# A change to a kernel

A Trainium2 kernel in raw Bass. Each change is traced through the code before it is run; then its result is given, and at the end why.

## The inputs

From the reference program:

~~~python
kernel_name = 'mk_flamingo_gated_d4_seqx_r4_c07a69'
~~~

The reference program's inputs, by name, type and shape:

~~~text
x: float32 [32, 112, 256]
ctx_1024: float32 [32, 375, 256]
mask_BxS2_bk0: bool [32, 375]
mask_BxSxS2_fk0: float32 [32, 112, 375]
mask_BxS2_bf1: bool [32, 375]
mask_BxSxS2_ik1: int32 [32, 112, 375]
g_xattn: float32 [4]
g_ffn: float32 [4]
L0_xattn_Wq: float32 [256, 256]
L0_xattn_bq: float32 [256]
L0_xattn_Wk: float32 [256, 256]
L0_xattn_bk: float32 [256]
L0_xattn_Wo: float32 [256, 256]
L0_xattn_bo: float32 [256]
L0_ffn_Wr: float32 [256, 8]
L0_ffn_norm_w: float32 [8, 256]
L0_ffn_Wg: float32 [8, 256, 512]
L0_ffn_Wu: float32 [8, 256, 512]
L0_ffn_Wd: float32 [8, 512, 256]
L0_ffn_f_norm: float32 [256]
L0_ffn_fWg: float32 [256, 128]
L0_ffn_fWu: float32 [256, 128]
L0_ffn_fWd: float32 [128, 256]
L1_ffn_ew: float32 [6, 3]
L1_ffn_act_w: float32 [6]
L1_ffn_We: float32 [20, 256, 256]
L1_ffn_be: float32 [20, 256]
L1_ffn_Wq: float32 [6, 256, 256]
L1_ffn_Wk: float32 [6, 256, 256]
L1_ffn_Wv: float32 [6, 256, 256]
L1_ffn_Wo: float32 [6, 256, 256]
L1_ffn_ln_g: float32 [256]
L1_ffn_ln_b: float32 [256]
L2_xattn_Wq: float32 [256, 256]
L2_xattn_bq: float32 [256]
L2_xattn_Wk: float32 [256, 256]
L2_xattn_bk: float32 [256]
L2_xattn_Wv: float32 [256, 256]
L2_xattn_bv: float32 [256]
L2_xattn_Wo: float32 [256, 256]
L2_xattn_bo: float32 [256]
L2_ffn_ternary_weight: int32 [256, 256]
L2_ffn_bias: float32 [256]
L2_ffn_act_scale: float32 []
L3_xattn_gamma: float32 [256]
L3_xattn_beta: float32 [256]
L3_ffn_router_w: float32 [8, 256]
L3_ffn_router_b: float32 [8]
L3_ffn_expert_weights: float32 [8, 256, 256]
~~~

## The kernel

This version passes the check below. Parts that the changes do not touch are left out, as marked.

~~~python
import concourse.bass as bass
from concourse import mybir
from itertools import count as counter
F32 = mybir.dt.float32
U32 = mybir.dt.uint32
I32 = mybir.dt.int32
U8 = mybir.dt.uint8
ALU = mybir.AluOpType
ACT = mybir.ActivationFunctionType
AX = mybir.AxisListType
B, S, D, L = 32, 112, 256, 375
P = 128
DC = D // P
KC = 3
KR = L // KC
NB = 8
ITERS = B // NB
BODY = 2 * NB
LN_EPS = 1e-5
BIG = 3e38
class Fields:
    pass
SERIAL = counter()
def sem(nc, name):
    return nc.alloc_semaphore(f"{name}_{next(SERIAL)}")
def sb(nc, name, shape, dtype):
    return nc.alloc_sbuf_tensor(f"{name}_{next(SERIAL)}", shape, dtype)
def batch(t, b):
    return t[:, bass.ds(b, 1), :].rearrange("p a d -> p (a d)")
def pipeline(count, stages):
    for t in range(count + max(lag for _, lag in stages)):
        for stage, lag in stages:
            if 0 <= t - lag < count:
                stage(t - lag)
def row(v):
    return v.rearrange("(a n) -> a n", a=1)
def column(v):
    return v.rearrange("(c p) -> p c", p=P)
def finish(k):
    with k.nc.Block() as block:
# ... lines 41 to 146 stand in the diff
    with nc.cleanup_on_exit():
        w = Fields()
        w.pad = sb(nc, "pad", [S, B * L], U8)
        w.a0 = sb(nc, "a0", [P, DC, D], F32)
        w.wo_t = sb(nc, "wo_t", [P, DC, D], F32)
        w.c0 = sb(nc, "c0", [P, DC], F32)
        w.wqk = sb(nc, "wqk", [P, DC], F32)
        w.bqbk = sb(nc, "bqbk", [S, 1], F32)
        w.gbo = sb(nc, "gbo", [S, D], F32)
        w.ctx_t = sb(nc, "ctx_t", [P, CT, DC, L], F32)
        w.wo_loaded = sem(nc, "wo_loaded")
        w.ctx_t_loaded = [sem(nc, f"ctx_t{j}_loaded") for j in range(CT)]
        stats = w.stats = sb(nc, "stats", [S, B, 6], F32)
        mean_var = w.mean_var = sb(nc, "mean_var", [S, B, 2], F32)
        var_eps = w.var_eps = sb(nc, "var_eps", [S, B], F32)
        rstd = w.rstd = sb(nc, "rstd", [S, B], F32)
        xn = w.xn = sb(nc, "xn", [S, XR, D], F32)
# ... lines 164 to 167 left out
        add = sb(nc, "add", [S, 2, L], F32)
# ... lines 169 to 174 left out
        XNT, Q, SCORE, PT, ATT, OUT = 0, 1, 2, 4, 5, 6
        QBK = 500
        GROUP = 4
        fill = k.queue.rearrange("(n p r) d -> n p (r d)", n=k.zero_dmas, p=P)
        names = ("stats_done mean_done eps_added rstd_done normed bias_added xn_transposed xn_t_copied q_done q_copied qbk_copied mask_copied masks_done "
# ... lines 180 to 194 stand in the diff
                    if j == 2 * CT:
                        for t, src in ((m.f_norm[:, :], (k.inputs["L0_ffn_f_norm"])), (m.fwg[:, :, :], k.inputs["L0_ffn_fWg"]),
                                       (m.fwu[:, :, :], k.inputs["L0_ffn_fWu"]), (m.fwd[:, :], k.inputs["L0_ffn_fWd"]),
                                       (m.wr[:, :, :], k.inputs["L0_ffn_Wr"])):
                            sp.dma_start(t, src).then_inc(m.s["shared_loaded"], 16)
                    if 2 * CT < j <= 2 * CT + E:
                        sp.dma_start(m.norm[:, j - 2 * CT - 1, :], (k.inputs["L0_ffn_norm_w"][j - 2 * CT - 1])).then_inc(m.s["norms_loaded"], 16)
                    if j == CT:
                        sp.dma_start(k.x_sb[:, BODY:B, :], k.inputs["x"][:, BODY:B, :]).then_inc(k.x_rest_loaded, 16)
                    else:
                        sp.dma_start(fill[j - CT - 1], k.zeros[:, :]).then_inc(k.queue_zeroed, 16)
                for n in range(B - CT - 1, B):
                    sp.dma_start(fill[n], k.zeros[:, :]).then_inc(k.queue_zeroed, 16)
# ... lines 208 to 210 left out
            def _(pool):
                def norm_scale(g):
                    cut = slice(g * GROUP, (g + 1) * GROUP)
                    pool.wait_ge(s["mean_done"], (g + 1) * GROUP)
                    pool.tensor_scalar(var_eps[:, cut], mean_var[:, cut, 1], LN_EPS, None, ALU.add).then_inc(s["eps_added"], 1)
                    pool.wait_ge(s["eps_added"], g + 1)
                    pool.tensor_tensor(rstd[:, cut], var_eps[:, cut], k.neg_half[0:S, 0:GROUP], ALU.pow).then_inc(s["rstd_done"], 1)
# ... lines 218 to 223 stand in the diff
                    pool.wait_ge(s["mask_copied"], j + 1)
                    pool.wait_ge(s["qbk_copied"], j + 1)
                    if j >= 2:
                        pool.wait_ge(s["logits_done"], j - 1)
# ... lines 228 to 238 stand in the diff
                    if j % GROUP == 2 and j // GROUP + 2 < B // GROUP:
                        norm_scale(j // GROUP + 2)
                    if j == 4:
                        pool.iota(m.iota_i[:, :], pattern=[[1, E]], base=0, channel_multiplier=0).then_inc(m.s["iota_ready"], 1)
                        pool.iota(m.base_i[:, :], pattern=[[CAPACITY, E]], base=0, channel_multiplier=0).then_inc(m.s["iota_ready"], 1)
                    add_bias(j)
                    if j + 1 < B:
                        masks(j + 1)
# ... lines 247 to 251 left out
            def _(dve):
                def statistics(j):
                    if GROUP <= j < 2 * NB and j % 2 == 0:
                        dve.wait_ge(k.x_loaded[j // 2], 16)
                    if j == 2 * NB:
                        dve.wait_ge(k.x_rest_loaded, 16)
                    dve.bn_stats(stats[:, j, :], batch(k.x_sb, j)).then_inc(s["stats_done"], 1)
                    dve.wait_ge(s["stats_done"], j + 1)
                    dve.bn_aggr(mean_var[:, j, :], stats[:, j, :]).then_inc(s["mean_done"], 1)
                def norm(j):
                    dve.wait_ge(s["rstd_done"], j // GROUP + 1)
                    dve.wait_ge(s["mean_done"], j + 1)
                    if j >= XR:
                        dve.wait_ge(s["xn_transposed"], j - XR + 1)
                    dve.tensor_scalar(xn[:, j % XR, :], batch(k.x_sb, j), mean_var[:, j, 0:1], rstd[:, j:j + 1], ALU.subtract, ALU.mult).then_inc(s["normed"], 1)
                def copy_qbk(j):
                    dve.wait_ge(s["q_copied"], j + 1)
                    dve.tensor_scalar(qbk[:, j:j + 1], k.ps[0:S, Q, QBK:QBK + 1], w.bqbk[:, :], None, ALU.add).then_inc(s["qbk_copied"], 1)
# ... lines 270 to 277 left out
                def row_gain(j):
# ... lines 279 to 282 left out
                    dve.tensor_scalar(gain[:, cut], gain[:, cut], k.tg[0:S, 0:1], None, ALU.mult).then_inc(s["gain_done"], 1)
                def residual(j):
                    x = batch(k.x_sb, j)
# ... lines 286 to 289 left out
                def out_statistics(j):
                    dve.wait_ge(s["residual_done"], j + 1)
                    dve.bn_stats(m.stats[:, j, :], batch(k.x_sb, j)).then_inc(m.s["stats_done"], 1)
# ... lines 293 to 306 stand in the diff
                        mask_scores(j)
                    if 0 <= j - LAG + 1 < B:
                        row_gain(j - LAG + 1)
                    if j + XR < B:
                        norm(j + XR)
                    for i in range(2 * GROUP if j == 0 else j + AHEAD, min(j + AHEAD + 1, B)):
                        statistics(i)
# ... lines 314 to 330 left out
            def _(act):
# ... lines 332 to 334 left out
                    if j >= 2:
                        act.wait_ge(s["q_done"], j - 1)
                    act.activation(xn_t[:, u, :, :], k.ps[:, XNT, 0:DC * S].rearrange("p (c q) -> p c q", c=DC), ACT.Copy).then_inc(s["xn_t_copied"], 1)
# ... lines 338 to 343 stand in the diff
                        ins = act.activation(q_t[:, u, a, :], k.ps[:, Q, a * S:(a + 1) * S], ACT.Identity, bias=w.c0[:, a:a + 1])
                    ins.then_inc(s["q_copied"], 1)
                def exp(j):
# ... lines 347 to 359 left out
                    if j >= 2:
                        act.wait_ge(s["out_done"], j - 1)
                    act.activation(att_t[:, u, :, :], k.ps[:, ATT, 0:DC * S].rearrange("p (c q) -> p c q", c=DC), ACT.Copy).then_inc(s["att_copied"], 1)
# ... lines 363 to 374 stand in the diff
                        copy_q(j + 1)
                    if 0 <= j - 2 < B:
                        copy_probs_t(j - 2)
# ... lines 378 to 388 left out
            def _(pe):
                def transpose_xn(j):
                    pe.wait_ge(s["normed"], j + 1)
                    if j:
                        pe.wait_ge(s["xn_t_copied"], j)
                    for c in range(DC):
                        mm = pe.transpose(k.ps[:, XNT, c * S:(c + 1) * S], xn[:, j % XR, c * P:(c + 1) * P], k.ident[0:S, 0:S])
                    mm.then_inc(s["xn_transposed"], 1)
                def project_q(j):
                    u = j % 2
                    pe.wait_ge(s["xn_t_copied"], j + 1)
# ... lines 400 to 405 stand in the diff
                    for c in range(DC):
                        mm = pe.matmul(k.ps[0:S, Q, QBK:QBK + 1], xn_t[:, u, c, :], w.wqk[:, c:c + 1], start=c == 0, stop=c == DC - 1)
                    mm.then_inc(s["q_done"], 1)
                def scores(j):
                    u = j % 2
                    pe.wait_ge(s["q_copied"], j + 1)
                    pe.wait_ge(w.ctx_t_loaded[j % CT], 16 * (j // CT + 1))
                    if j >= 2:
                        pe.wait_ge(s["logits_done"], j - 1)
                    for c in range(DC):
                        mm = pe.matmul(k.ps[0:S, SCORE + u, 0:L], q_t[:, u, c, :], w.ctx_t[:, j % CT, c, :], start=c == 0, stop=c == DC - 1)
# ... lines 417 to 425 left out
                def attend(j):
                    u = j % 2
                    if j < NB:
                        pe.wait_ge(k.ctx_first[j], 16)
# ... lines 430 to 434 left out
                    for a in range(DC):
                        for r in range(KC):
                            mm = pe.matmul(k.ps[:, ATT, a * S:(a + 1) * S], k.ctx_sb[0:KR, j % NB, r, a * P:(a + 1) * P], probs_t[:, u, r, :],
                                           start=r == 0, stop=r == KC - 1)
                    mm.then_inc(s["att_done"], 1)
                def project_out(j):
                    u = j % 2
                    pe.wait_ge(s["att_copied"], j + 1)
                    if j == 0:
                        pe.wait_ge(w.wo_loaded, 16)
                    if j >= 2:
                        pe.wait_ge(s["residual_done"], j - 1)
# ... lines 447 to 452 stand in the diff
                for j in range(B + LAG):
                    if j + 2 < B:
# ... lines 455 to 468 left out
def routed_statistics(k, r, dve, j):
    dve.bn_stats(r.stats[:, j, :], batch(k.x_sb, j)).then_inc(r.stats_done, 1)
    if j not in ROUTES:
        dve.wait_ge(r.stats_done, j)
        dve.bn_aggr(r.mean_var[:, j - 1, :], r.stats[:, j - 1, :]).then_inc(r.mean_done, 1)
def last_routed_mean(k, r, dve, j):
    dve.wait_ge(r.stats_done, j + 1)
    dve.bn_aggr(r.mean_var[:, j, :], r.stats[:, j, :]).then_inc(r.mean_done, 1)
def routed_scales(k, r, pool, g):
    cut = slice(ROUTES[g], ROUTES[g + 1])
    pool.wait_ge(r.mean_done, ROUTES[g + 1])
    pool.tensor_scalar(r.var_eps[:, cut], r.mean_var[:, cut, 1], LN_EPS, None, ALU.add).then_inc(r.eps_added, 1)
    pool.wait_ge(r.eps_added, g + 1)
    pool.tensor_tensor(r.rstd[:, cut], r.var_eps[:, cut], k.neg_half[0:S, 0:ROUTES[g + 1] - ROUTES[g]], ALU.pow).then_inc(r.rstd_done, 1)
def routed_storage(k, r):
# ... lines 484 to 489 left out
    r.stats = sb(nc, "stats", [S, B, 6], F32)
    r.mean_var = sb(nc, "mean_var", [S, B, 2], F32)
    r.var_eps = sb(nc, "var_eps", [S, B], F32)
    r.rstd = sb(nc, "rstd", [S, B], F32)
    r.stats_done = sem(nc, "stats_done")
    r.mean_done = sem(nc, "mean_done")
    r.eps_added = sem(nc, "eps_added")
    r.rstd_done = sem(nc, "rstd_done")
# ... lines 498 to 501 left out
def masked_storage(k, e):
    nc = k.nc
    e.stats = sb(nc, "stats", [S, B, 6], F32)
    e.mean_var = sb(nc, "mean_var", [S, B, 2], F32)
    e.var_eps = sb(nc, "var_eps", [S, B], F32)
    e.rstd = sb(nc, "rstd", [S, B], F32)
    names = "stats_done mean_done eps_added rstd_done"
    e.s = {n: sem(nc, n) for n in names.split()}
def masked_scale(k, e, pool, g):
    cut = slice(4 * g, 4 * (g + 1))
    pool.wait_ge(e.s["mean_done"], 4 * (g + 1))
    pool.tensor_scalar(e.var_eps[:, cut], e.mean_var[:, cut, 1], LN_EPS, None, ALU.add).then_inc(e.s["eps_added"], 1)
    pool.wait_ge(e.s["eps_added"], g + 1)
    pool.tensor_tensor(e.rstd[:, cut], e.var_eps[:, cut], k.neg_half[0:S, 0:4], ALU.pow).then_inc(e.s["rstd_done"], 1)
def masked_statistics(k, e, dve, j):
    dve.bn_stats(e.stats[:, j, :], batch(k.x_sb, j)).then_inc(e.s["stats_done"], 1)
    dve.wait_ge(e.s["stats_done"], j + 1)
    dve.bn_aggr(e.mean_var[:, j, :], e.stats[:, j, :]).then_inc(e.s["mean_done"], 1)
def masked_attention(k, r, e):
# ... lines 521 to 524 left out
    CT, MR, LAG, XR, AHEAD = 4, 3, 3, 4, 10
    mask_dram = k.inputs["mask_BxSxS2_ik1"]
    with nc.cleanup_on_exit():
        mask_in = sb(nc, "mask_in", [S, MR, 2, L], I32)
        ctx_t = sb(nc, "ctx_t", [P, CT, DC, L], F32)
        xn = sb(nc, "xn", [S, XR, D], F32)
# ... lines 531 to 533 left out
        add = sb(nc, "add", [S, 2, L], F32)
# ... lines 535 to 546 left out
        XNT, SCORE, PT, OUT = 0, 2, 4, 6
        GROUP = 4
# ... lines 549 to 551 left out
        s = {n: sem(nc, n) for n in names.split()}
        ctx_loaded = [sem(nc, f"ctx{j}_loaded") for j in range(NB)]
        ctx_t_loaded = [sem(nc, f"ctx_t{j}_loaded") for j in range(CT)]
        mask_loaded = [sem(nc, f"mask{j}_loaded") for j in range(MR)]
        with nc.Block() as block:
            @block.sync
            def _(sp):
# ... lines 559 to 562 left out
                def load_ctx_t(j):
                    if j >= CT:
                        sp.wait_ge(s["scores_done"], j - CT + 1)
                    sp.dma_start(ctx_t[:, j % CT, :, :], k.ctx_t_dram[j]).then_inc(ctx_t_loaded[j % CT], 16)
# ... lines 567 to 576 left out
            def _(pool):
                def add_beta(j):
# ... lines 579 to 581 left out
                    pool.wait_ge(s["normed"], j + 1)
# ... lines 583 to 607 left out
            def _(dve):
                def norm(j):
                    dve.wait_ge(e.s["rstd_done"], j // GROUP + 1)
                    dve.wait_ge(e.s["mean_done"], j + 1)
                    if j >= XR:
                        dve.wait_ge(s["xn_transposed"], j - XR + 1)
                    dve.tensor_scalar(xn[:, j % XR, :], batch(k.x_sb, j), e.mean_var[:, j, 0:1], e.rstd[:, j:j + 1], ALU.subtract, ALU.mult).then_inc(s["normed"], 1)
# ... lines 615 to 773 left out
def searched_edges():
    first = 0
# ... lines 776 to 782 left out
def searched_storage(k, net):
    nc = k.nc
    net.wq, net.wqh, net.wkh, net.wv, net.wo = (sb(nc, name, [P, NODES, DC, D], F32) for name in ("wq", "wqh", "wkh", "wv", "wo"))
    net.bqh, net.bkh, net.bv, net.bo = (sb(nc, name, [P, NODES, DC], F32) for name in ("bqh", "bkh", "bv", "bo"))
# ... lines 787 to 790 left out
    net.be = sb(nc, "be", [P, EDGES, DC], F32)
    net.be_s = sb(nc, "be_s", [P, NODES, 3, DC], F32)
    net.mean_var = sb(nc, "net_mean_var", [S, NB, 2], F32)
    net.rstd = sb(nc, "net_rstd", [S, NB], F32)
# ... lines 795 to 798 left out
    def load_raw(sp, n):
        c, i = divmod(n, 5)
        t, src = ((net.wq, k.inputs["L1_ffn_We"][edges[c][0][0]]), (net.wqh, k.inputs["L1_ffn_Wq"][c]), (net.wkh, k.inputs["L1_ffn_Wk"][c]),
# ... lines 802 to 806 left out
G = NB
# ... lines 808 to 822 left out
    w.norm = sb(nc, "norm", [P, E, DC], F32)
# ... lines 824 to 826 left out
    w.base = sb(nc, "base", [S, E], F32)
    w.counts = sb(nc, "counts", [S, E], F32)
    w.stats = sb(nc, "stats", [S, B, 6], F32)
    w.mean_var = sb(nc, "mean_var", [S, B, 2], F32)
    w.var_eps = sb(nc, "var_eps", [S, B], F32)
    w.rstd = sb(nc, "rstd", [S, B], F32)
# ... lines 833 to 838 left out
def token_scales(k, w, pool, g, part):
    s = w.s
    cut = slice(g * G, (g + 1) * G)
    half, neg_half = k.half[0:S, 0:G], k.neg_half[0:S, 0:G]
# ... lines 843 to 857 left out
def route_tokens(k, w, net):
# ... lines 859 to 861 left out
    with nc.cleanup_on_exit():
# ... lines 863 to 893 left out
        with nc.Block() as block:
            @block.sync
            def _(sp):
                for e in range(EXPERT_RING):
                    load_expert(k, w, sp, e)
            @block.gpsimd
            def _(pool):
                for part in range(3):
                    token_scales(k, w, pool, GROUPS - 1, part)
                pool.wait_ge(k.queue_zeroed, k.zero_dmas * 16)
                for g in range(GROUPS):
                    pool.wait_ge(s["put_ready"], g + 1)
                    for j in range(G):
                        for r in range(TOP_K):
                            pool.indirect_dma_start(k.queue[:, :], bass.IndirectOffsetOnAxis(ap=put_at[:, g, r, j:j + 1], axis=0), xr[g][:, j, :], None,
                                                    bounds_check=ROWS - 1, oob_is_err=False).then_inc(scattered[g], 16)
                for g in range(GROUPS):
                    pool.wait_ge(scattered[g], 16 * G * TOP_K)
            @block.vector
            def _(dve):
# ... lines 914 to 974 left out
                def set_gains(g):
                    cut = slice(g * G, (g + 1) * G)
                    tg = k.tg[0:S, 4:5]
# ... lines 978 to 1202 left out
            def _(dve):
                def copy_out(u):
                    if u >= 2:
                        dve.wait_ge(rows_out[u - 2], 16)
                    for b in range(2):
                        dve.wait_ge(s["down_done"], 2 * u + b + 1)
                        dve.tensor_copy(out[:, u % 2, 2 * b:2 * b + 2, :], k.ps[:, DOWN + b, :].rearrange("p (t d) -> p t d", t=2)).then_inc(s["out_copied"], 1)
                for n in range(N * FC):
                    u, f = divmod(n, FC)
                    dve.wait_ge(s["gated_done"], n + 1)
                    dve.wait_ge(s["up_done"], n + 1)
                    if u >= 2 and f == 0:
                        dve.wait_ge(s["down_done"], 2 * (u - 1))
                    dve.tensor_tensor(hidden[:, u % 2, f, :], gated[:, n % 2, :], k.ps[:, UP + n % 2, :], ALU.mult).then_inc(s["hidden_done"], 1)
                    if f == 1 and u:
                        copy_out(u - 1)
                copy_out(N - 1)
# ... lines 1220 to 1262 left out
def gathered_attention(k, w, net):
# ... lines 1264 to 1266 left out
    CT, MR, LAG, XR, FR = 4, 3, 3, 4, 5
# ... lines 1268 to 1273 left out
    with nc.cleanup_on_exit():
        mask_in = sb(nc, "mask_in", [S, MR, 2, L], F32)
        ctx_t = sb(nc, "ctx_t", [P, CT, DC, L], F32)
# ... lines 1277 to 1279 left out
        stats = sb(nc, "stats", [S, B, 6], F32)
        mean_var = sb(nc, "mean_var", [S, B, 2], F32)
        var_eps = sb(nc, "var_eps", [S, B], F32)
        rstd = sb(nc, "rstd", [S, B], F32)
        xn = sb(nc, "xn", [S, XR, D], F32)
        xn_t = sb(nc, "xn_t", [P, 2, DC, S], F32)
        keep = sb(nc, "keep", [S, 2, L], F32)
        add = sb(nc, "add", [S, 2, L], F32)
# ... lines 1288 to 1294 left out
        XNT, SCORE, PT, OUT, PRODUCT, BIAS = 0, 1, 3, 4, 6, 7
# ... lines 1296 to 1305 left out
        ctx_t_loaded = [sem(nc, f"ctx_t{j}_loaded") for j in range(CT)]
        mask_loaded = [sem(nc, f"mask{j}_loaded") for j in range(MR)]
        with nc.Block() as block:
            @block.sync
            def _(sp):
# ... lines 1311 to 1314 left out
                def load_ctx_t(j):
                    if j >= CT:
                        sp.wait_ge(s["scores_done"], j - CT + 1)
                    sp.dma_start(ctx_t[:, j % CT, :, :], k.ctx_t_dram[j]).then_inc(ctx_t_loaded[j % CT], 16)
# ... lines 1319 to 1350 left out
                    pool.tensor_scalar(var_eps[:, cut], mean_var[:, cut, 1], LN_EPS, None, ALU.add).then_inc(s["eps_added"], 1)
                    pool.wait_ge(s["eps_added"], g + 1)
                    pool.tensor_tensor(rstd[:, cut], var_eps[:, cut], k.neg_half[0:S, 0:j1 - j0], ALU.pow).then_inc(s["rstd_done"], 1)
# ... lines 1354 to 1364 left out
                pool.tensor_scalar(w.var_eps[:, 0:NB], net.mean_var[:, :, 1], LN_EPS, None, ALU.add).then_inc(net.s["eps_added"], 1)
                pool.wait_ge(net.s["eps_added"], 1)
                pool.tensor_tensor(net.rstd[:, :], w.var_eps[:, 0:NB], k.neg_half[0:S, 0:NB], ALU.pow).then_inc(net.s["rstd_done"], 1)
                pool.wait_ge(net.s["rstd_done"], 1)
            @block.vector
            def _(dve):
# ... lines 1371 to 1377 left out
                def statistics(j):
                    dve.wait_ge(s["added"], TOP_K * (j + 1))
                    dve.bn_stats(stats[:, j, :], batch(k.x_sb, j)).then_inc(s["stats_done"], 1)
                    dve.wait_ge(s["stats_done"], j + 1)
                    dve.bn_aggr(mean_var[:, j, :], stats[:, j, :]).then_inc(s["mean_done"], 1)
                def norm(j):
                    dve.wait_ge(s["rstd_done"], group_of[j] + 1)
                    dve.wait_ge(s["mean_done"], j + 1)
                    if j >= XR:
                        dve.wait_ge(s["xn_transposed"], j - XR + 1)
                    dve.tensor_scalar(xn[:, j % XR, :], batch(k.x_sb, j), mean_var[:, j, 0:1], rstd[:, j:j + 1], ALU.subtract, ALU.mult).then_inc(s["normed"], 1)
# ... lines 1389 to 1611 left out
    m.wq_t, m.wk_t, m.wv_t, m.wo_t = (k.ctx_sb[:, i, 0:DC, :] for i in range(4))
    m.ctx_t = [k.ctx_sb[:, i, :, :].rearrange("p r d -> p (r d)")[:, 0:DC * L].rearrange("p (c l) -> p c l", c=DC) for i in (4, 5)]
    m.gbo = k.ctx_sb[0:S, 6, 0, :]
    m.bq, m.bk, m.bv = (k.ctx_sb[:, 7, 0, 2 * i:2 * i + DC] for i in range(3))
# ... lines 1616 to 1620 left out
    m.ctx_t_loaded = [sem(nc, f"ctx_t{j}_loaded") for j in range(2)]
def searched_network(k, w, m):
    nc = k.nc
    edges = searched_edges()
    with nc.cleanup_on_exit():
# ... lines 1626 to 1633 left out
        xn = sb(nc, "xn", [S, PAIR, D], F32)
# ... lines 1635 to 1646 left out
        EVEN, ODD, SCORE, PT = 0, 1, 2, 6
# ... lines 1648 to 1672 left out
        with nc.Block() as block:
            @block.sync
            def _(sp):
                for t, src in ((m.wq_t, "L2_xattn_Wq"), (m.wk_t, "L2_xattn_Wk"), (m.wv_t, "L2_xattn_Wv"), (m.wo_t, "L2_xattn_Wo")):
                    sp.dma_start(t, k.inputs[src]).then_inc(m.s["weights_loaded"], 16)
                for t, src in ((m.bq, "L2_xattn_bq"), (m.bk, "L2_xattn_bk"), (m.bv, "L2_xattn_bv")):
                    sp.dma_start(t, k.inputs[src]).then_inc(m.s["rows_loaded"], 16)
                sp.dma_start(m.gbo, row(k.inputs["L2_xattn_bo"]).partition_broadcast(S)).then_inc(m.s["rows_loaded"], 16)
                for j in range(2):
                    sp.dma_start(m.ctx_t[j], k.ctx_t_dram[j]).then_inc(m.ctx_t_loaded[j], 16)
            @block.gpsimd
            def _(pool):
                pool.memset(m.head_scale, -QSCALE).then_inc(m.s["filled"], 1)
                pool.wait_ge(m.s["filled"], 1)
                pool.affine_select(out=m.head_scale, in_=m.head_scale, compare_op=ALU.is_gt, fill=0.0,
                                   base=1, pattern=[[-HD2, P // HD2]], channel_multiplier=1).then_inc(m.s["narrowed"], 1)
                pool.wait_ge(m.s["narrowed"], 1)
                pool.affine_select(out=m.head_scale, in_=m.head_scale, compare_op=ALU.is_gt, fill=0.0,
                                   base=HD2, pattern=[[HD2, P // HD2]], channel_multiplier=-1).then_inc(m.s["narrowed"], 1)
# ... lines 1692 to 2019 left out
    f.stats = sb(nc, "stats", [S, B, 6], F32)
    f.mean_var = sb(nc, "mean_var", [S, B, 2], F32)
    f.var_eps = sb(nc, "var_eps", [S, B], F32)
    f.rstd = sb(nc, "rstd", [S, B], F32)
# ... lines 2024 to 2030 left out
    cut = slice(2 * p0, 2 * p1)
    pool.wait_ge(f.s["mean_done"], 2 * p1)
    pool.tensor_scalar(f.var_eps[:, cut], f.mean_var[:, cut, 1], LN_EPS, None, ALU.add).then_inc(f.s["eps_added"], 1)
    pool.wait_ge(f.s["eps_added"], g + 1)
    pool.tensor_tensor(f.rstd[:, cut], f.var_eps[:, cut], k.neg_half[0:S, 0:2 * (p1 - p0)], ALU.pow).then_inc(f.s["rstd_done"], 1)
# ... lines 2036 to 2047 left out
def many_headed_attention(k, w, f):
    nc = k.nc
    with nc.cleanup_on_exit():
        w.pad = sb(nc, "pad", [S, B * L], U8)
        w.v = sb(nc, "v", [KR, 2, KC, H2, VW], F32)
        w.pad_loaded = sem(nc, "pad_loaded")
        stats = sb(nc, "stats", [S, 2, 6], F32)
        mean_var = sb(nc, "mean_var", [S, 2, 2], F32)
        var_eps = sb(nc, "var_eps", [S, 2], F32)
        rstd = sb(nc, "rstd", [S, 2], F32)
        xn = sb(nc, "xn", [S, 2, D], F32)
# ... lines 2059 to 2062 left out
        add = sb(nc, "add", [S, 2, L], F32)
# ... lines 2064 to 2070 left out
        SCORE, PT, ATT, SMALL = 0, 4, 6, 7
# ... lines 2072 to 2077 left out
        with nc.Block() as block:
            @block.sync
            def _(sp):
                sp.dma_start(w.pad[:, :], k.inputs["mask_BxS2_bf1"].rearrange("(a b) k -> a (b k)", a=1).partition_broadcast(S)).then_inc(w.pad_loaded, 16)
                for j in range(2, B):
                    if j == 4:
                        sp.dma_start(f.ternary_i[:, :, :], k.inputs["L2_ffn_ternary_weight"]).then_inc(f.s["weights_loaded"], 16)
                        sp.dma_start(f.scale[:, :], row(k.inputs["L2_ffn_act_scale"]).partition_broadcast(P)).then_inc(f.s["rows_loaded"], 16)
                        for u in range(2):
                            sp.dma_start(f.bias[:, u * D:(u + 1) * D], row(k.inputs["L2_ffn_bias"])).then_inc(f.s["rows_loaded"], 16)
                    sp.wait_ge(s["v2_done"], j - 1)
                    sp.dma_start(w.ctx_t[j % 2], k.ctx_t_dram[j]).then_inc(w.ctx_t_loaded[j % 2], 16)
# ... lines 2090 to 2095 left out
                    pool.tensor_scalar(var_eps[:, u:u + 1], mean_var[:, u, 1:2], LN_EPS, None, ALU.add).then_inc(s["eps_added"], 1)
                    pool.wait_ge(s["eps_added"], j + 1)
                    pool.tensor_tensor(rstd[:, u:u + 1], var_eps[:, u:u + 1], k.neg_half[0:S, 0:1], ALU.pow).then_inc(s["rstd_done"], 1)
# ... lines 2099 to 2101 left out
                    pool.tensor_scalar(xn[:, u, :], x, mean_var[:, u, 0:1], rstd[:, u:u + 1], ALU.subtract, ALU.mult).then_inc(s["normed"], 1)
# ... lines 2103 to 2121 left out
            def _(dve):
                def statistics(j):
                    if j >= 2:
                        dve.wait_ge(s["normed"], j - 1)
                    dve.bn_stats(stats[:, j % 2, :], batch(k.x_sb, j)).then_inc(s["stats_done"], 1)
                    dve.wait_ge(s["stats_done"], j + 1)
                    dve.bn_aggr(mean_var[:, j % 2, :], stats[:, j % 2, :]).then_inc(s["mean_done"], 1)
# ... lines 2129 to 2150 left out
                def norm_att(j):
# ... lines 2152 to 2157 left out
                    half = H2 // DC
# ... lines 2159 to 2400 left out
def ternary_layer(k, f, e):
    nc = k.nc
    PAIRS = B // 2
    AHEAD = 6
    XT, OUT, OUTS = 0, 2, 4
# ... lines 2406 to 2415 left out
            def _(sp):
                for j in range(NB):
                    sp.dma_start(k.ctx_sb[:, j, :, :], k.inputs["ctx_1024"][j]).then_inc(ctx_loaded[j], 16)
                for j in range(NB):
                    sp.wait_ge(ctx_loaded[j], 16)
            @block.gpsimd
            def _(pool):
                for g in range(EARLY_GROUPS, len(TERNARY_GROUPS)):
                    ternary_scales(k, f, pool, g)
                masked_scale(k, e, pool, 0)
                pool.wait_ge(e.s["rstd_done"], 1)
            @block.scalar
            def _(act):
                def normalise(p):
                    act.wait_ge(f.s["shifts_done"], [p < p1 for _, p1 in TERNARY_GROUPS].index(True) + 1)
                    if p >= 4:
                        act.wait_ge(s["clipped"], p - 3)
                    for u in range(2):
                        j = 2 * p + u
                        ins = act.activation(normal[:, p % 4, u, :], k.x_sb[:, j, :], ACT.Identity, bias=f.shift[:, j:j + 1], scale=f.gain[:, j:j + 1])
                    ins.then_inc(s["normed"], 1)
                def copy(p):
                    if p >= 3:
                        act.wait_ge(s["out_done"], p - 2)
                    act.wait_ge(s["transposed"], p + 1)
                    act.activation(steps_t[:, p % 3, :], k.ps[:, XT + p % 2, 0:2 * DC * S], ACT.Copy, scale=f.scale[:, :]).then_inc(s["copied"], 1)
                pipeline(PAIRS, [(normalise, 0), (copy, 2)])
# ... lines 2443 to 2512 left out
def routed_layer(k, r):
    nc = k.nc
    with nc.cleanup_on_exit():
        xn = sb(nc, "xn", [S, NB, D], F32)
# ... lines 2517 to 2537 left out
        with nc.Block() as block:
            @block.sync
            def _(sp):
                for j in range(0, B, 2):
                    sp.wait_ge(s["added"], E3 * (j + 2))
                    sp.dma_start(k.out[j:j + 2].rearrange("b s d -> s b d"), k.x_sb[:, j:j + 2, :]).then_inc(k.stored, 16)
            @block.gpsimd
            def _(pool):
                for g in range(1, GROUPS):
                    routed_scales(k, r, pool, g)
            @block.vector
            def _(dve):
# ... lines 2550 to 2556 left out
                def norm(j):
                    dve.wait_ge(r.rstd_done, group_of[j] + 1)
                    dve.wait_ge(r.mean_done, j + 1)
                    if j >= XN:
                        dve.wait_ge(s["transposed"], j - XN + 1)
                    dve.tensor_scalar(xn[:, j % XN, :], batch(k.x_sb, j), r.mean_var[:, j, 0:1], r.rstd[:, j:j + 1], ALU.subtract, ALU.mult).then_inc(s["normed"], 1)
# ... lines 2563 to 2651 left out
            def _(act):
                for g in range(GROUPS):
                    cut = slice(ROUTES[g], ROUTES[g + 1])
                    for j in range(ROUTES[g], ROUTES[g + 1]):
                        act.wait_ge(s["transposed"], j + 1)
                        act.activation(xn_t[:, j, :, :], k.ps[:, XT + j % 2, 0:DC * S].rearrange("p (a t) -> p a t", a=DC), ACT.Copy).then_inc(s["xt_copied"], 1)
                    act.wait_ge(s["exps_ready"], g + 1)
                    act.activation(exps[:, cut, :], logits[:, cut, :], ACT.Exp).then_inc(s["exps_done"], 1)
            @block.tensor
            def _(pe):
                def transpose(j):
                    pe.wait_ge(s["normed"], j + 1)
# ... lines 2664 to 2712 left out
def build(nc, k):
    k.nc = nc
    with nc.cleanup_on_exit(), nc.allow_non_contiguous_dma(reason="bias vectors as columns"):
        k.x_sb = sb(nc, "x_sb", [S, B, D], F32)
        k.ctx_sb = sb(nc, "ctx_sb", [P, NB, KC, D], F32)
        k.ident = sb(nc, "ident", [P, P], F32)
        k.tri = sb(nc, "tri", [P, P], F32)
        k.ones = sb(nc, "ones", [P, P], F32)
        k.neg_half = sb(nc, "neg_half", [P, 16], F32)
        k.half = sb(nc, "half", [P, 16], F32)
        k.gates = sb(nc, "gates", [P, 8], F32)
        k.tg = sb(nc, "tg", [P, 8], F32)
        k.queue = nc.dram_tensor("queue", (ROWS, D), F32).ap()
        k.outputs = nc.dram_tensor("outputs", (ROWS, D), F32).ap()
        k.zeros = sb(nc, "zeros", [P, 2 * D], F32)
        k.zero_dmas = ROWS // (2 * P)
        k.stored = sem(nc, "stored")
# ... lines 2730 to 2735 stand in the diff
        m = Fields()
        many_headed_storage(k, m)
        with nc.cleanup_on_exit():
            net = Fields()
            searched_storage(k, net)
            with nc.cleanup_on_exit():
                w = Fields()
# ... lines 2743 to 2771 left out
ROW = 768
# ... lines 2773 to 2791 left out
def kernel(**inputs):
# ... lines 2793 to 2798 left out
    k.inputs = {}
# ... lines 2800 to 2805 left out
        k.inputs[name] = ap
    ctx_t = _np.asarray(inputs["ctx_1024"]).transpose(0, 2, 1).reshape(B, DC, P, L).transpose(0, 2, 1, 3).reshape(B, P, DC * L)
    ctx_t = _np.ascontiguousarray(_np.pad(ctx_t, ((0, 0), (0, 0), (0, ROW - DC * L))))
    arrays["in_ctx_1024_T_dram"] = ctx_t
    ctx_ap = nc.dram_tensor("in_ctx_1024_T_dram", ctx_t.shape, F32, kind="ExternalInput").ap()
    k.ctx_t_dram = [ctx_ap[j, :, 0:DC * L].rearrange("p (c l) -> p c l", c=DC) for j in range(B)]
# ... lines 2812 to 2818 left out
~~~

## The check

Each version is built for the chip and then run in the instruction-level simulator with its race detector on. The run must end, and the outputs must be finite and agree with the reference within bounds. A version can fail by a data race, a semaphore race, a deadlock, NaN or inf, wrong values, a read of memory that it has not written, or a refusal by the build. The simulator fills memory that was never written with NaN and refuses most reads of bytes that still belong to an earlier tile.

## Change 1, to the kernel above

~~~diff
--- before.py
+++ after.py
@@ -41,106 +41,112 @@
         @block.sync
         def _(sp):
             sp.wait_ge(k.stored, 16 * (B // 2))
-def begin(k, w, s):
+def opening_storage(k, o):
     nc = k.nc
-    with nc.cleanup_on_exit():
-        gates_loaded = sem(nc, "gates_loaded")
-        tanh_done = sem(nc, "tanh_done")
-        zeroed = sem(nc, "zeroed")
-        consts_ready = sem(nc, "consts_ready")
-        weights_loaded = sem(nc, "weights_loaded")
-        columns_loaded = sem(nc, "columns_loaded")
-        products_ready = sem(nc, "products_ready")
-        columns_ready = sem(nc, "columns_ready")
-        bias_product = sem(nc, "bias_product")
-        evacuated = sem(nc, "evacuated")
-        wq = sb(nc, "l0_wq", [P, DC, D], F32)
-        wk = sb(nc, "l0_wk", [P, DC, D], F32)
-        bq = sb(nc, "l0_bq", [P, DC], F32)
-        bk = sb(nc, "l0_bk", [P, DC], F32)
-        bqk = sb(nc, "l0_bqk", [P, DC], F32)
-        bo = sb(nc, "l0_bo", [S, D], F32)
-        with nc.Block() as block:
-            @block.sync
-            def _(sp):
-                for t, src in ((wq, k.inputs["L0_xattn_Wq"]), (wk, k.inputs["L0_xattn_Wk"])):
-                    sp.dma_start(t[:, :, :], src).then_inc(weights_loaded, 16)
-                for j in range(2):
-                    sp.dma_start(k.x_sb[:, 2 * j:2 * j + 2, :], k.inputs["x"][:, 2 * j:2 * j + 2, :]).then_inc(k.x_loaded[j], 16)
-                sp.dma_start(w.wo_t[:, :, :], k.inputs["L0_xattn_Wo"]).then_inc(w.wo_loaded, 16)
-                for j in range(2):
-                    sp.dma_start(w.ctx_t[:, j, :, :], k.ctx_t_dram[j]).then_inc(w.ctx_t_loaded[j], 16)
-                sp.dma_start(w.pad[:, :], k.inputs["mask_BxS2_bk0"].rearrange("(a b) k -> a (b k)", a=1).partition_broadcast(S)).then_inc(k.pad_loaded, 16)
-            @block.gpsimd
-            def _(pool):
-                pool.memset(k.ident[:, :], 0.0)
-                pool.memset(k.tri[:, :], 1.0).then_inc(zeroed, 1)
-                pool.memset(k.ones[:, :], 1.0)
-                pool.memset(k.neg_half[:, :], -0.5)
-                pool.memset(k.half[:, :], 0.5)
-                pool.wait_ge(zeroed, 1)
-                pool.affine_select(out=k.ident[:, :], in_=k.ident[:, :], compare_op=ALU.not_equal, fill=1.0,
-                                   base=0, pattern=[[-1, P]], channel_multiplier=1)
-                pool.affine_select(out=k.tri[:, :], in_=k.tri[:, :], compare_op=ALU.is_gt, fill=0.0,
-                                   base=0, pattern=[[1, P]], channel_multiplier=-1).then_inc(consts_ready, 1)
-                pool.memset(k.zeros[:, :], 0.0)
-                pool.wait_ge(consts_ready, 1)
-                pool.wait_ge(s["mean_done"], 4)
-                pool.tensor_scalar(w.var_eps[:, 0:4], w.mean_var[:, 0:4, 1], LN_EPS, None, ALU.add).then_inc(s["eps_added"], 1)
-                pool.wait_ge(s["eps_added"], 1)
-                pool.tensor_tensor(w.rstd[:, 0:4], w.var_eps[:, 0:4], k.neg_half[0:S, 0:4], ALU.pow).then_inc(s["rstd_done"], 1)
-            @block.scalar
-            def _(act):
-                act.dma_start(bq[:, :], (k.inputs["L0_xattn_bq"])).then_inc(columns_loaded, 16)
-                act.dma_start(bk[:, :], (k.inputs["L0_xattn_bk"])).then_inc(columns_loaded, 16)
-                act.dma_start(bo[:, :], row(k.inputs["L0_xattn_bo"]).partition_broadcast(S)).then_inc(columns_loaded, 16)
-                act.dma_start(k.gates[:, 0:4], row(k.inputs["g_xattn"]).partition_broadcast(P)).then_inc(gates_loaded, 16)
-                act.dma_start(k.gates[:, 4:8], row(k.inputs["g_ffn"]).partition_broadcast(P)).then_inc(gates_loaded, 16)
-                for j in range(2):
-                    act.dma_start(k.ctx_sb[:, j, :, :], k.inputs["ctx_1024"][j]).then_inc(k.ctx_first[j], 16)
-                act.wait_ge(gates_loaded, 32)
-                act.activation(k.tg[:, :], k.gates[:, :], ACT.Tanh).then_inc(tanh_done, 1)
-            @block.vector
-            def _(dve):
-                dve.wait_ge(columns_loaded, 48)
-                dve.tensor_tensor(bqk[:, :], bq[:, :], bk[:, :], ALU.mult).then_inc(bias_product, 1)
-                for j in range(4):
-                    dve.wait_ge(k.x_loaded[j // 2], 16)
-                    dve.bn_stats(w.stats[:, j, :], batch(k.x_sb, j)).then_inc(s["stats_done"], 1)
-                    dve.wait_ge(s["stats_done"], j + 1)
-                    dve.bn_aggr(w.mean_var[:, j, :], w.stats[:, j, :]).then_inc(s["mean_done"], 1)
-                dve.wait_ge(products_ready, 1)
-                dve.tensor_scalar(w.a0[:, :, :], k.ps[:, 0:2, 0:D], -1.0, None, ALU.mult)
-                dve.wait_ge(s["rstd_done"], 1)
-                for j in range(2):
-                    dve.tensor_scalar(w.xn[:, j, :], batch(k.x_sb, j), w.mean_var[:, j, 0:1], w.rstd[:, j:j + 1], ALU.subtract, ALU.mult).then_inc(s["normed"], 1)
-                dve.wait_ge(tanh_done, 1)
-                dve.tensor_scalar(w.gbo[:, :], bo[:, :], k.tg[0:S, 0:1], None, ALU.mult)
-                dve.wait_ge(columns_ready, 1)
-                dve.tensor_scalar(w.c0[:, :], k.ps[:, 4, 0:DC], -1.0, None, ALU.mult)
-                dve.tensor_scalar(w.wqk[:, :], k.ps[:, 4, 8:8 + DC], -1.0, None, ALU.mult)
-                dve.tensor_scalar(w.bqbk[:, :], k.ps[0:S, 5, 0:1], -1.0, None, ALU.mult).then_inc(evacuated, 1)
-                dve.wait_ge(evacuated, 1)
-            @block.tensor
-            def _(pe):
-                pe.wait_ge(consts_ready, 1)
-                pe.wait_ge(weights_loaded, 32)
-                for a in range(DC):
-                    cut = slice(a * P, (a + 1) * P)
-                    for c in range(DC):
-                        mm = pe.matmul(k.ps[:, a, 0:D], wq[:, c, cut], wk[:, c, :], start=c == 0, stop=c == DC - 1)
-                mm.then_inc(products_ready, 1)
-                pe.wait_ge(columns_loaded, 48)
-                for a in range(DC):
-                    cut = slice(a * P, (a + 1) * P)
-                    for c in range(DC):
-                        pe.matmul(k.ps[:, 4, a:a + 1], wk[:, c, cut], bq[:, c:c + 1], start=c == 0, stop=c == DC - 1)
-                    for c in range(DC):
-                        pe.matmul(k.ps[:, 4, 8 + a:9 + a], wq[:, c, cut], bk[:, c:c + 1], start=c == 0, stop=c == DC - 1)
-                pe.wait_ge(bias_product, 1)
-                for c in range(DC):
-                    mm = pe.matmul(k.ps[0:S, 5, 0:1], k.ones[:, 0:S], bqk[:, c:c + 1], start=c == 0, stop=c == DC - 1)
-                mm.then_inc(columns_ready, 1)
+    o.wq = sb(nc, "l0_wq", [P, DC, D], F32)
+    o.wk = sb(nc, "l0_wk", [P, DC, D], F32)
+    o.bq = sb(nc, "l0_bq", [P, DC], F32)
+    o.bk = sb(nc, "l0_bk", [P, DC], F32)
+    o.bqk = sb(nc, "l0_bqk", [P, DC], F32)
+    o.bo = sb(nc, "l0_bo", [S, D], F32)
+    names = ("gates_loaded tanh_done zeroed consts_ready zeros_ready weights_loaded columns_loaded product_ready columns_ready bias_product "
+             "a_copied gbo_done columns_copied")
+    o.s = {n: sem(nc, n) for n in names.split()}
+    o.PRODUCT, o.COLUMNS, o.BIAS = 6, 4, 5
+def opening_loads(k, w, o, sp):
+    def load_x(j):
+        sp.dma_start(k.x_sb[:, 2 * j:2 * j + 2, :], k.inputs["x"][:, 2 * j:2 * j + 2, :]).then_inc(k.x_loaded[j], 16)
+    def load_ctx_t(j):
+        sp.dma_start(w.ctx_t[:, j, :, :], k.ctx_t_dram[j]).then_inc(w.ctx_t_loaded[j], 16)
+    def load_pad(first, count, loaded):
+        sp.dma_start(w.pad[:, first * L:(first + count) * L],
+                     k.inputs["mask_BxS2_bk0"][first:first + count].rearrange("(a b) k -> a (b k)", a=1).partition_broadcast(S)).then_inc(loaded, 16)
+    load_x(0)
+    for t, src in ((o.wq, k.inputs["L0_xattn_Wq"]), (o.wk, k.inputs["L0_xattn_Wk"])):
+        sp.dma_start(t[:, :, :], src).then_inc(o.s["weights_loaded"], 16)
+    load_x(1)
+    load_ctx_t(0)
+    load_pad(0, 4, k.pad_loaded)
+    for j in range(2, 4):
+        load_x(j)
+    load_ctx_t(1)
+    sp.dma_start(w.wo_t[:, :, :], k.inputs["L0_xattn_Wo"]).then_inc(w.wo_loaded, 16)
+    load_ctx_t(2)
+    load_pad(4, B - 4, k.pad_rest_loaded)
+    load_x(4)
+    load_ctx_t(3)
+    for j in range(5, NB):
+        load_x(j)
+def opening_constants(k, w, o, s, pool):
+    pool.memset(k.ident[:, :], 0.0)
+    pool.memset(k.tri[:, :], 1.0).then_inc(o.s["zeroed"], 1)
+    pool.memset(k.ones[:, :], 1.0)
+    pool.memset(k.neg_half[:, :], -0.5)
+    pool.memset(k.half[:, :], 0.5)
+    pool.wait_ge(o.s["zeroed"], 1)
+    pool.affine_select(out=k.ident[:, :], in_=k.ident[:, :], compare_op=ALU.not_equal, fill=1.0,
+                       base=0, pattern=[[-1, P]], channel_multiplier=1)
+    pool.affine_select(out=k.tri[:, :], in_=k.tri[:, :], compare_op=ALU.is_gt, fill=0.0,
+                       base=0, pattern=[[1, P]], channel_multiplier=-1).then_inc(o.s["consts_ready"], 1)
+    pool.memset(k.zeros[:, :], 0.0).then_inc(o.s["zeros_ready"], 1)
+    pool.wait_ge(o.s["consts_ready"], 1)
+    pool.wait_ge(s["mean_done"], 4)
+    pool.tensor_scalar(w.var_eps[:, 0:4], w.mean_var[:, 0:4, 1], LN_EPS, None, ALU.add).then_inc(s["eps_added"], 1)
+    pool.wait_ge(s["eps_added"], 1)
+    pool.tensor_tensor(w.rstd[:, 0:4], w.var_eps[:, 0:4], k.neg_half[0:S, 0:4], ALU.pow).then_inc(s["rstd_done"], 1)
+def opening_gates(k, o, act):
+    act.dma_start(k.gates[:, 0:4], row(k.inputs["g_xattn"]).partition_broadcast(P)).then_inc(o.s["gates_loaded"], 16)
+    act.dma_start(k.gates[:, 4:8], row(k.inputs["g_ffn"]).partition_broadcast(P)).then_inc(o.s["gates_loaded"], 16)
+    act.dma_start(o.bq[:, :], (k.inputs["L0_xattn_bq"])).then_inc(o.s["columns_loaded"], 16)
+    act.dma_start(o.bk[:, :], (k.inputs["L0_xattn_bk"])).then_inc(o.s["columns_loaded"], 16)
+    act.dma_start(o.bo[:, :], row(k.inputs["L0_xattn_bo"]).partition_broadcast(S)).then_inc(o.s["columns_loaded"], 16)
+    for j in range(2):
+        act.dma_start(k.ctx_sb[:, j, :, :], k.inputs["ctx_1024"][j]).then_inc(k.ctx_first[j], 16)
+    act.wait_ge(o.s["gates_loaded"], 32)
+    act.activation(k.tg[:, :], k.gates[:, :], ACT.Tanh).then_inc(o.s["tanh_done"], 1)
+def opening_vectors(k, w, o, s, dve):
+    def norm(j):
+        dve.tensor_scalar(w.xn[:, j, :], batch(k.x_sb, j), w.mean_var[:, j, 0:1], w.rstd[:, j:j + 1], ALU.subtract, ALU.mult).then_inc(s["normed"], 1)
+    for j in range(4):
+        dve.wait_ge(k.x_loaded[j // 2], 16)
+        dve.bn_stats(w.stats[:, j, :], batch(k.x_sb, j)).then_inc(s["stats_done"], 1)
+        dve.wait_ge(s["stats_done"], j + 1)
+        dve.bn_aggr(w.mean_var[:, j, :], w.stats[:, j, :]).then_inc(s["mean_done"], 1)
+    dve.wait_ge(o.s["columns_loaded"], 48)
+    dve.tensor_tensor(o.bqk[:, :], o.bq[:, :], o.bk[:, :], ALU.mult).then_inc(o.s["bias_product"], 1)
+    dve.wait_ge(s["rstd_done"], 1)
+    for j in range(2):
+        norm(j)
+    dve.wait_ge(o.s["product_ready"], 1)
+    dve.tensor_scalar(w.a0[:, :, :], k.ps[:, o.PRODUCT:o.PRODUCT + 2, 0:D], -1.0, None, ALU.mult).then_inc(o.s["a_copied"], 1)
+    dve.wait_ge(o.s["columns_ready"], 1)
+    dve.tensor_scalar(w.c0[:, :], k.ps[:, o.COLUMNS, 0:DC], -1.0, None, ALU.mult).then_inc(o.s["columns_copied"], 1)
+    dve.tensor_scalar(w.wqk[:, :], k.ps[:, o.COLUMNS, 8:8 + DC], -1.0, None, ALU.mult).then_inc(o.s["columns_copied"], 1)
+    dve.tensor_scalar(w.bqbk[:, :], k.ps[0:S, o.BIAS, 0:1], -1.0, None, ALU.mult).then_inc(o.s["columns_copied"], 1)
+    for j in range(2, 4):
+        norm(j)
+    dve.wait_ge(o.s["tanh_done"], 1)
+    dve.tensor_scalar(w.gbo[:, :], o.bo[:, :], k.tg[0:S, 0:1], None, ALU.mult).then_inc(o.s["gbo_done"], 1)
+    dve.wait_ge(o.s["columns_copied"], 3)
+def opening_products(k, o, pe):
+    pe.wait_ge(o.s["consts_ready"], 1)
+    pe.wait_ge(o.s["weights_loaded"], 32)
+    for a in range(DC):
+        cut = slice(a * P, (a + 1) * P)
+        for c in range(DC):
+            mm = pe.matmul(k.ps[:, o.PRODUCT + a, 0:D], o.wq[:, c, cut], o.wk[:, c, :], start=c == 0, stop=c == DC - 1)
+    mm.then_inc(o.s["product_ready"], 1)
+    pe.wait_ge(o.s["columns_loaded"], 48)
+    for a in range(DC):
+        cut = slice(a * P, (a + 1) * P)
+        for c in range(DC):
+            pe.matmul(k.ps[:, o.COLUMNS, a:a + 1], o.wk[:, c, cut], o.bq[:, c:c + 1], start=c == 0, stop=c == DC - 1)
+        for c in range(DC):
+            pe.matmul(k.ps[:, o.COLUMNS, 8 + a:9 + a], o.wq[:, c, cut], o.bk[:, c:c + 1], start=c == 0, stop=c == DC - 1)
+    pe.wait_ge(o.s["bias_product"], 1)
+    for c in range(DC):
+        mm = pe.matmul(k.ps[0:S, o.BIAS, 0:1], k.ones[:, 0:S], o.bqk[:, c:c + 1], start=c == 0, stop=c == DC - 1)
+    mm.then_inc(o.s["columns_ready"], 1)
 def first_attention(k, m):
     nc = k.nc
     CT, XR, AHEAD, LAG = 4, 4, 10, 3
@@ -180,15 +186,13 @@
                  "scores_done logits_done probs_done probs_transposed probs_t_copied att_done att_copied out_done inv_done gain_done residual_done")
         s = {n: sem(nc, n) for n in names.split()}
         ctx_loaded = [sem(nc, f"ctx{j}_loaded") for j in range(NB)]
-        begin(k, w, s)
+        o = Fields()
+        opening_storage(k, o)
         with nc.Block() as block:
             @block.sync
             def _(sp):
-                for j in range(NB):
-                    if j >= 2:
-                        sp.dma_start(k.x_sb[:, 2 * j:2 * j + 2, :], k.inputs["x"][:, 2 * j:2 * j + 2, :]).then_inc(k.x_loaded[j], 16)
-                    if 2 <= j < CT:
-                        sp.dma_start(w.ctx_t[:, j, :, :], k.ctx_t_dram[j]).then_inc(w.ctx_t_loaded[j], 16)
+                opening_loads(k, w, o, sp)
+                sp.wait_ge(o.s["zeros_ready"], 1)
                 for j in range(CT, B):
                     sp.wait_ge(s["scores_done"], j - CT + 1)
                     sp.dma_start(w.ctx_t[:, j % CT, :, :], k.ctx_t_dram[j]).then_inc(w.ctx_t_loaded[j % CT], 16)
@@ -218,6 +222,8 @@
                 def copy_mask(j):
                     if j == 0:
                         pool.wait_ge(k.pad_loaded, 16)
+                    if j == 4:
+                        pool.wait_ge(k.pad_rest_loaded, 16)
                     pool.tensor_copy(mask_f[:, j % 2, :], w.pad[:, j * L:(j + 1) * L]).then_inc(s["mask_copied"], 1)
                 def masks(j):
                     u = j % 2
@@ -228,11 +234,14 @@
                     pool.tensor_scalar(add[:, u, :], mask_f[:, u, :], BIG, qbk[:, j:j + 1], ALU.mult, ALU.add).then_inc(s["masks_done"], 1)
                 def add_bias(j):
                     x = batch(k.x_sb, j)
+                    if j == 0:
+                        pool.wait_ge(o.s["gbo_done"], 1)
                     pool.wait_ge(s["normed"], j + 1)
                     pool.tensor_tensor(x, x, w.gbo[:, :], ALU.add).then_inc(s["bias_added"], 1)
+                opening_constants(k, w, o, s, pool)
                 copy_mask(0)
+                masks(0)
                 norm_scale(1)
-                masks(0)
                 for j in range(B):
                     if j + 1 < B:
                         copy_mask(j + 1)
@@ -293,14 +302,14 @@
                 def out_mean(j):
                     dve.wait_ge(m.s["stats_done"], j + 1)
                     dve.bn_aggr(m.mean_var[:, j, :], m.stats[:, j, :]).then_inc(m.s["mean_done"], 1)
-                for j in range(GROUP, 2 * GROUP):
-                    statistics(j)
-                norm(2)
-                norm(3)
+                opening_vectors(k, w, o, s, dve)
                 copy_qbk(0)
                 for j in range(B + LAG + 1):
                     if j + 1 < B:
                         copy_qbk(j + 1)
+                    if j == 0:
+                        for i in range(GROUP, 2 * GROUP):
+                            statistics(i)
                     if 0 <= j - LAG - 1 < B:
                         residual(j - LAG - 1)
                     if j < B:
@@ -338,6 +347,8 @@
                 def copy_q(j):
                     u = j % 2
                     act.wait_ge(s["q_done"], j + 1)
+                    if j == 0:
+                        act.wait_ge(o.s["columns_copied"], 1)
                     if j >= 2:
                         act.wait_ge(s["scores_done"], j - 1)
                     for a in range(DC):
@@ -363,12 +374,13 @@
                 def load_ctx(j):
                     act.wait_ge(s["att_done"], j - NB + 1)
                     act.dma_start(k.ctx_sb[:, j % NB, :, :], k.inputs["ctx_1024"][j % B]).then_inc(ctx_loaded[j % NB], 16)
-                for j in range(2, NB):
-                    act.dma_start(k.ctx_sb[:, j, :, :], k.inputs["ctx_1024"][j]).then_inc(k.ctx_first[j], 16)
+                opening_gates(k, o, act)
                 copy_xn(0)
                 copy_xn(1)
                 copy_q(0)
                 for j in range(B + LAG):
+                    if j < NB - 2:
+                        act.dma_start(k.ctx_sb[:, j + 2, :, :], k.inputs["ctx_1024"][j + 2]).then_inc(k.ctx_first[j + 2], 16)
                     if j + 2 < B:
                         copy_xn(j + 2)
                     if j + 1 < B:
@@ -400,6 +412,9 @@
                     if j:
                         pe.wait_ge(s["q_copied"], j)
                         pe.wait_ge(s["qbk_copied"], j)
+                    else:
+                        pe.wait_ge(o.s["a_copied"], 1)
+                        pe.wait_ge(o.s["columns_copied"], 3)
                     for a in range(DC):
                         for c in range(DC):
                             pe.matmul(k.ps[:, Q, a * S:(a + 1) * S], w.a0[:, c, a * P:(a + 1) * P], xn_t[:, u, c, :], start=c == 0, stop=c == DC - 1)
@@ -447,6 +462,7 @@
                     for c in range(DC):
                         mm = pe.matmul(k.ps[0:S, OUT + j % 2, 0:D], att_t[:, u, c, :], w.wo_t[:, c, :], start=c == 0, stop=c == DC - 1)
                     mm.then_inc(s["out_done"], 1)
+                opening_products(k, o, pe)
                 transpose_xn(0)
                 transpose_xn(1)
                 project_q(0)
@@ -2730,6 +2746,7 @@
         k.x_loaded = [sem(nc, f"x{j}_loaded") for j in range(NB)]
         k.ctx_first = [sem(nc, f"ctx_first{j}") for j in range(NB)]
         k.pad_loaded = sem(nc, "pad_loaded")
+        k.pad_rest_loaded = sem(nc, "pad_rest_loaded")
         k.x_rest_loaded = sem(nc, "x_rest_loaded")
         k.queue_zeroed = sem(nc, "queue_zeroed")
         k.ps = nc.alloc_psum_tensor("ps", [P, 8, 512], F32)
~~~

### Trace

1. The hunks, in order.
 - `begin` and its own Block go. `opening_storage`, `opening_loads`, `opening_constants`, `opening_gates`, `opening_vectors` and `opening_products` replace it. The a0 product moves from banks 0-1 to 6-7; the columns stay in bank 4 and the bias in bank 5. New semaphores: `zeros_ready`, `a_copied`, `gbo_done`, `columns_copied`.
 - SP: every opening load sits in front of the ring loop, with a wait on `zeros_ready`.
 - Pool: `copy_mask` waits `pad_rest_loaded` at j 4; `add_bias` waits `gbo_done` at j 0; `opening_constants` comes first; `masks(0)` now precedes `norm_scale(1)`.
 - DVE: `opening_vectors` first; statistics 4..7 move into loop trip 0, behind `copy_qbk(1)`.
 - ACT: `copy_q(0)` waits `columns_copied`; `opening_gates` first; the loads of `ctx_sb` slots 2..7 move into trips 0..5.
 - PE: `project_q(0)` waits `a_copied` and `columns_copied`; `opening_products` first.
 - `build` gains `k.pad_rest_loaded`.

2. Storage. `begin(k, w, s)` stood after the scope's printed buffers and allocated `wq, wk, bq, bk, bqk, bo` on top of them. `opening_storage` stands at the same point with the same six shapes, so the peak in bytes is unchanged. Semaphores: 13 against 10 at that point, plus one in `k`. The Trainium skill gives 256 per NeuronCore; the full sum is not printable, but growth is four. The two adjacent strings in `names` join as `bias_product a_copied`, because the first ends in a space.

3. SP. x pairs issued: 0, 1, 2, 3, 4, then 5..7, so all eight `x_loaded` get 16 once. `ctx_t` slots 0..3 are each loaded once, and `scores` wants `16 * (j // CT + 1)`, which is 16 for j 0..3. Slot 0 is refilled at j=4 after `scores_done` 1. The mask goes as rows 0..3 (bytes 0..1499) and rows 4..31 (bytes 1500..11999), disjoint, one semaphore each. Pool's `copy_mask(0)` waits for the first and `copy_mask(4)` for the second, in order on one queue; rows 1..3 lie in the first part. `fill` DMAs read `k.zeros`; SP passes `zeros_ready` first, and its increment is on the memset of zeros itself. Closed.

4. Constants. Does PE's transpose read a finished `k.ident`? The increment of `consts_ready` is on the later `tri` select. Pool's queue is strict FIFO, and an instruction completes only when all eight cores are done, while each core takes instructions in sequence; so the later completion covers the earlier select. PE waits `consts_ready` at the head of `opening_products`, ahead of `transpose_xn(0)`. `k.ones` and `k.neg_half` precede the same increment. Pool itself waits for it before its `pow`. Closed.

5. DVE opening. `bn_stats` 0..3 wait `x_loaded[0]` and `[1]`; `stats_done` goes 1..4 with a wait before each `bn_aggr`; `mean_done` reaches 4. Pool then produces `rstd_done` 1. `norm(0)` and `norm(1)` follow `rstd_done >= 1`, which by way of Pool's wait on `mean_done` 4 also orders the `mean_var` read. `norm(2)` and `norm(3)` sit later on that queue and use group 0 as well, x pair 1 already awaited; `xn` slots 2 and 3 are fresh. `normed` totals 4, and loop trip 0 continues with `norm(4)`. `w.bqbk` is read by `copy_qbk(0)` on the same engine: `dve.wait_ge(o.s["columns_copied"], 3)` stands between. `k.tg`, read by DVE's `row_gain`, follows DVE's wait on `tanh_done`. `o.bo` follows `columns_loaded` 48, the total of three DMAs.

6. PSUM. Do the moved products meet the main loop's banks?
 - PE writes 6-7 and increments `product_ready` on the last matmul; MATMULs complete in program order. DVE reads 6-7 only then. Meanwhile PE writes 4 and 5, other banks.
 - DVE reads 4 and 5 after `columns_ready`, while PE may transpose into bank 0 and ACT read bank 0 behind the transposes. No shared bank.
 - `project_q(0)` waits `a_copied` 1 and `columns_copied` 3. Hence every later PE write to PT (4), ATT (5) or OUT (6, 7), being after it on PE, follows the DVE reads. Q is bank 1 and SCORE banks 2-3, unused by the opening.
 - The groups in bank 4 run one after another with `start` at each, as separate columns; a cleared bit keeps finished data.

7. New reads of copied data. PE reads `w.a0` and `w.wqk` after the two waits above. ACT reads `w.c0` in `copy_q(0)` after `columns_copied` 1; the first increment is the one on the `c0` write, and all three are issued in order by DVE, so value 1 can only mean `c0` done. Pool reads `w.gbo` in `add_bias(0)` after `gbo_done` 1. `w.wo_t` is read after `wo_loaded`.

8. Is there a cycle in the opening? ACT tanh needs only DMAs. DVE stats need DMAs; Pool rstd needs DVE stats; DVE `norm(0)` needs Pool. PE's products need weights, constants, columns and `bias_product`, which DVE issues before waiting on rstd. PE transpose 0 needs `normed` 1; ACT `copy_xn(0)` then releases transpose 1. `project_q(0)` needs DVE's copies, which need PE's earlier products and nothing later. DVE's final wait in the opening needs only its own copies. `copy_qbk(0)` needs ACT `copy_q(0)`, which needs `q_done` 1. It resolves.

9. Reordering of `statistics(4..7)` against Pool. Pool: `masks(0)` waits `qbk_copied` 1, from DVE `copy_qbk(0)`. `norm_scale(1)` waits `mean_done` 8. DVE in trip 0 first does `copy_qbk(1)`, needing `q_copied` 2. ACT trip 0 does `copy_xn(2)` (needs transpose 2, `normed` 3, already given, and `q_done` 1), then `copy_q(1)`, needing PE `project_q(1)`, whose waits are `q_copied` 1 and `qbk_copied` 1. None depends on Pool past `rstd_done` 1. If PE runs `scores(0)` in front, that needs only `q_copied` 1 and `ctx_t`. The PE loop's order in lines 455 to 468 is left out, but neither printed function closes a loop. Then statistics 4..7 bring `mean_done` to 8, Pool issues `rstd_done` 2, and DVE's `norm(4)` at the end of trip 0 is released. `mask_scores(0)` has `masks_done` 1 already. Statistics 8..10 follow in trip 0 and 11 in trip 1, so `norm_scale(2)` at Pool trip 2 gets `mean_done` 12. The last trips are unchanged.

10. `ctx_sb` loads. ACT trip 0 loads slot 2 and trip 5 slot 7, each with its own `ctx_first`. `attend(j)` for j<8 waits on that semaphore, and slots 0 and 1 come from `opening_gates`. Could `attend(2)` wait on an issue ACT cannot reach? Trip 0's issue is the first thing in ACT's loop, far ahead of `copy_probs_t(2)` in trip 4, which `attend(2)` needs anyway. Slot 7 is issued in trip 5, and its attention needs the copy of trip 9. `load_ctx(8)` refills slot 0 after `att_done` 1, and its wait chain is per slot. Closed.

11. Weighing. Each ordering that the removed Block gave is replaced by a named wait: zeros, ident, a0, c0, wqk, bqbk, gbo. The riskiest new access is PE's later use of banks 4 to 7, which the opening's results occupied; `pe.wait_ge(o.s["columns_copied"], 3)` with `a_copied` in `project_q(0)` closes it. The remaining risk lies in left-out lines, such as a further reader of the mask or of a constant. The forecast is a pass.

Verdict before the run: it passes the check (chance of passing: 88 in 100).

### Result

The version passed the check.

## Why change 1 passed

A near version failed with a semaphore race:

~~~text
SemaphoreRace: Pool (I-199) waits for semaphore $117 pad_loaded_27 >= 16, which can be met by SP (I-57) (incremented it to 16) and also by SP (I-63) (incremented it to 32): on hardware the wait may pass after either.
~~~

From that version to this one:

~~~diff
--- before.py
+++ after.py
@@ -59,7 +59,7 @@
     def load_ctx_t(j):
         sp.dma_start(w.ctx_t[:, j, :, :], k.ctx_t_dram[j]).then_inc(w.ctx_t_loaded[j], 16)
-    def load_pad(first, count):
+    def load_pad(first, count, loaded):
         sp.dma_start(w.pad[:, first * L:(first + count) * L],
-                     k.inputs["mask_BxS2_bk0"][first:first + count].rearrange("(a b) k -> a (b k)", a=1).partition_broadcast(S)).then_inc(k.pad_loaded, 16)
+                     k.inputs["mask_BxS2_bk0"][first:first + count].rearrange("(a b) k -> a (b k)", a=1).partition_broadcast(S)).then_inc(loaded, 16)
     load_x(0)
     for t, src in ((o.wq, k.inputs["L0_xattn_Wq"]), (o.wk, k.inputs["L0_xattn_Wk"])):
@@ -67,5 +67,5 @@
     load_x(1)
     load_ctx_t(0)
-    load_pad(0, 4)
+    load_pad(0, 4, k.pad_loaded)
     for j in range(2, 4):
         load_x(j)
@@ -73,5 +73,5 @@
     sp.dma_start(w.wo_t[:, :, :], k.inputs["L0_xattn_Wo"]).then_inc(w.wo_loaded, 16)
     load_ctx_t(2)
-    load_pad(4, B - 4)
+    load_pad(4, B - 4, k.pad_rest_loaded)
     load_x(4)
     load_ctx_t(3)
@@ -221,6 +221,8 @@
                     pool.tensor_tensor(rstd[:, cut], var_eps[:, cut], k.neg_half[0:S, 0:GROUP], ALU.pow).then_inc(s["rstd_done"], 1)
                 def copy_mask(j):
-                    if j in (0, 4):
-                        pool.wait_ge(k.pad_loaded, 16 * (j // 4 + 1))
+                    if j == 0:
+                        pool.wait_ge(k.pad_loaded, 16)
+                    if j == 4:
+                        pool.wait_ge(k.pad_rest_loaded, 16)
                     pool.tensor_copy(mask_f[:, j % 2, :], w.pad[:, j * L:(j + 1) * L]).then_inc(s["mask_copied"], 1)
                 def masks(j):
@@ -2745,4 +2747,5 @@
         k.ctx_first = [sem(nc, f"ctx_first{j}") for j in range(NB)]
         k.pad_loaded = sem(nc, "pad_loaded")
+        k.pad_rest_loaded = sem(nc, "pad_rest_loaded")
         k.x_rest_loaded = sem(nc, "x_rest_loaded")
         k.queue_zeroed = sem(nc, "queue_zeroed")
~~~

The break could most easily have come in the split of the mask load. The change turns one DMA into two: `load_pad(0, 4, k.pad_loaded)` and `load_pad(4, B - 4, k.pad_rest_loaded)`. SP issues both with no wait on the first between them, so both can be in flight together.

In the near version both incremented `k.pad_loaded`, and Pool waited for `16 * (j // 4 + 1)`, that is 16 and then 32. The message names the pair: Pool (I-199) waits for `pad_loaded_27 >= 16`, which SP (I-57) or SP (I-63) can meet. `copy_mask(0)` could then read `w.pad` before rows 0..3 had fully landed.

The deciding rule is in the message and in the Trainium skill's DMA page: completion on one queue is not FIFO, up to 16 engines post partial increments, and two DMAs in flight on one semaphore can fill each other's count. Each needs its own semaphore when both are in flight together and its data is waited for separately.

Here `pool.wait_ge(k.pad_loaded, 16)` has one source, and `pool.wait_ge(k.pad_rest_loaded, 16)` at `j == 4` has another. The kernel before the change was protected because a single DMA loaded the whole mask. What the near version would do on a chip is not run.

The trace in hindsight. The forecast was right. Step 3 decided it: "disjoint, one semaphore each" is the property that the near version lacked, although step 11 ranked the PSUM banks as the riskiest access and did not name the mask split.

Step 9 is false in one detail: `project_q(1)`, "whose waits are `q_copied` 1 and `qbk_copied` 1". It also runs `pe.wait_ge(s["xn_t_copied"], j + 1)`, here 2. `copy_xn(0)` and `copy_xn(1)` supply that before ACT's loop, so no cycle follows.

Step 9 also rested on PE's loop order, left out, and step 2 on a semaphore total that cannot be formed. The pass settles both for the simulator and the build.

To carry over. When one load is split into several DMAs that are in flight together, check that each DMA whose data is waited for separately increments its own semaphore. A threshold of 16 on a shared one does not tell which DMA has landed; only the full total, here 32, covers both.
